# A change to a kernel

A Trainium2 kernel in Tile. Each change is traced through the code before it is run; then its result is given, and at the end why.

## The inputs

The reference program's inputs, by name, type and shape:

~~~text
x: float32 [4096, 256]
adj: int32 [4096, 4096]
L0_gnn_W1: float32 [8, 256, 32]
L0_gnn_a1: float32 [8, 64]
L0_gnn_W2: float32 [8, 256, 32]
L0_gnn_a2: float32 [8, 64]
L1_gnn_w_qkv: float32 [256, 768]
L1_gnn_w_proj: float32 [256, 256]
L1_gnn_b_proj: float32 [256]
L1_gnn_w1: float32 [256, 1024]
L1_gnn_b1: float32 [1024]
L1_gnn_w2: float32 [1024, 256]
L1_gnn_b2: float32 [256]
L1_gnn_g1: float32 [256]
L1_gnn_be1: float32 [256]
L1_gnn_g2: float32 [256]
L1_gnn_be2: float32 [256]
~~~

## The kernel

This version passes the check below. Parts that the changes do not touch are left out, as marked.

~~~python
from contextlib import ExitStack
import concourse.bass as bass
import concourse.tile as tile
from concourse import mybir
from concourse.masks import make_identity
from concourse._compat import with_exitstack
F32 = mybir.dt.float32
BF = mybir.dt.bfloat16
F16 = mybir.dt.float16
F8 = mybir.dt.float8e4
I32 = mybir.dt.int32
I8 = mybir.dt.int8
# ... lines 13 to 19 left out
P = 128
# ... lines 21 to 45 left out
):
    nc = tc.nc
    N, D = x.shape
    H, _, O = gat_w1.shape
    F = w1.shape[1]
    NT = N // P
    DC = D // P
    FC = F // P
    NB = 512
    NNB = N // NB
# ... lines 56 to 59 left out
    VW = 3 * O
# ... lines 61 to 74 left out
    KR = 2 * H + 1
# ... lines 76 to 87 left out
    with tc.tile_pool(name="ps_x", bufs=4, space=PSUM) as ps_x:
        for q in range(NT // 4):
# ... lines 90 to 93 left out
            for c in range(DC):
                pt = ps_x.tile([P, NB], F32, name="pt")
# ... lines 96 to 105 left out
    def to_rows(dst, cols, k, ps_pool):
        for q in range(NT // 8):
            pr = ps_pool.tile([KR, 8, P], BF, name="pr", tag="turn")
# ... lines 109 to 129 left out
    def row_peaks(peak, t, v, score, ps_pool, pool):
        part = pool.tile([P, H, NNB], F32, name="part")
        for w in range(NNB):
            cols = slice(w * NB, (w + 1) * NB)
# ... lines 134 to 141 left out
    def shift_rows(peak, tops, ps_pool, pool):
        cols = pool.tile([P, NT, KR], BF, name="shift_cols")
# ... lines 144 to 171 left out
    def gat_layer(src_t, dst_t, w, a, first):
        with ExitStack() as layer:
            prep = layer.enter_context(tc.tile_pool(name="prep", bufs=1))
# ... lines 175 to 197 left out
            terms = prep.tile([P, NT, 2 * H], F32, name="terms")
            steep = prep.tile([P, NT, H], F32, name="steep")
            mean = prep.tile([P, DC], F32, name="mean")
            with ExitStack() as scope:
                rows = scope.enter_context(tc.tile_pool(name="rows", bufs=3))
                work = scope.enter_context(tc.tile_pool(name="peak_work", bufs=2))
                once = scope.enter_context(tc.tile_pool(name="peak_once", bufs=1))
                ps_t = scope.enter_context(tc.tile_pool(name="ps_t", bufs=2, space=PSUM))
# ... lines 206 to 231 left out
                for t in range(NT):
                    v = load_rows(rows, t, first)
                    if first:
                        if t % 2 == 0:
                            stage = work.tile([P, NT, 2 * P], BF, name="stage")
                        for q in range(NT // 8):
                            pt = ps_t.tile([P, 8, P], BF, name="pv", tag="turn")
# ... lines 239 to 258 left out
            work = layer.enter_context(tc.tile_pool(name="gat_work", bufs=2))
# ... lines 260 to 262 left out
            ps_m = layer.enter_context(tc.tile_pool(name="ps_m", bufs=2, space=PSUM))
            v_sb = new_values(vals, "v_sb")
            for t in range(NT):
                pv = ps_m.tile([P, NB], F32, name="misc")
# ... lines 267 to 288 left out
            for nb in range(NNB):
                cols = slice(nb * NB, (nb + 1) * NB)
# ... lines 291 to 295 left out
                for c in range(DC):
                    num = tail.tile([P, NB], F32, name="num")
                    den = tail.tile([P, NB], F32, name="den")
                    for hp in range(c * HC // 2, (c + 1) * HC // 2):
                        slope = work.tile([P, 2, NB], F32, name="slope")
                        for j in range(2):
                            h = 2 * hp + j
                            pr = ps_m.tile([P, NB], F32, name="misc")
# ... lines 304 to 375 left out
                    nc.vector.scalar_tensor_tensor(
                        half, num, 0.0, half, op0=ALU.max, op1=ALU.add
                    )
                    nc.vector.tensor_tensor(
                        dst_t[:, c, cols], half, src_t[:, c, cols], op=ALU.add
# ... lines 381 to 412 left out
    def layer_norm(xs, gamma, beta, ps_pool):
# ... lines 414 to 427 left out
        for c in range(DC):
            nc.vector.tensor_tensor(cen[:, c, :], cen[:, c, :], dev, op=ALU.mult)
            nc.vector.tensor_scalar(
# ... lines 431 to 435 left out
                op1=ALU.add,
# ... lines 437 to 441 left out
    ) as ps_q:
        wq_sb = qkv_w.tile([P, DC, 3 * D], F32, name="wq_sb")
        nc.sync.dma_start(wq_sb, w_qkv.rearrange("(c p) e -> p c e", p=P))
        for nb in range(NNB):
            cols = slice(nb * NB, (nb + 1) * NB)
            nc.sync.dma_start(x_spill[nb], feat_a[:, :, cols])
            hn = layer_norm(feat_a[:, :, cols], g1_sb, be1_sb, ps_q)
            for s, to in ((0, q_t), (1, k_t)):
                for c in range(DC):
# ... lines 451 to 459 left out
                    if s == 0:
                        nc.scalar.mul(to[:, c, cols], pq, SCALE)
                    else:
                        nc.vector.tensor_copy(to[:, c, cols], pq)
            for t in range(TB):
                pv = ps_q.tile([P, NB], F32, name="misc")
                for k in range(DC):
                    nc.tensor.matmul(
                        pv[:, :D],
# ... lines 469 to 473 left out
                put_values(v_sb, nb * TB + t, pv[:, :D])
    def head(t, h):
        return t[h % HC * O : (h % HC + 1) * O, h // HC, :]
    with ExitStack() as scope:
        rows = scope.enter_context(tc.tile_pool(name="t_rows", bufs=3))
        work = scope.enter_context(tc.tile_pool(name="t_peak_work", bufs=2))
        once = scope.enter_context(tc.tile_pool(name="t_peak_once", bufs=1))
        ps_p = scope.enter_context(tc.tile_pool(name="t_ps_p", bufs=3, space=PSUM))
        ps_t = scope.enter_context(tc.tile_pool(name="t_ps_t", bufs=2, space=PSUM))
        peak = once.tile([P, NT, H], F32, name="t_peak")
        for t in range(NT):
            v = load_rows(rows, t, False)
            to_bias(v, ALU.is_equal)
            def add_qk(ps, h, cols):
                nc.tensor.matmul(
                    ps,
                    head(q_t, h)[:, t * P : (t + 1) * P],
                    head(k_t, h)[:, cols],
# ... lines 492 to 495 left out
        top = once.tile([P, NT, H], F32, name="t_top")
# ... lines 497 to 499 left out
    work = ctx.enter_context(tc.tile_pool(name="t_work", bufs=2))
# ... lines 501 to 503 left out
    ps_m = ctx.enter_context(tc.tile_pool(name="t_ps_m", bufs=2, space=PSUM))
    for nb in range(NNB):
        cols = slice(nb * NB, (nb + 1) * NB)
# ... lines 507 to 510 left out
        for c in range(DC):
            den = ln.tile([P, NB], F32, name="t_den", tag="dev")
            for hp in range(c * HC // 2, (c + 1) * HC // 2):
                av = ps_a.tile([P, NB], F32, name="av")
                for mt in range(NT):
                    ps = ps_s.tile([P, 2, NB], F32, name="ps")
                    for j in range(2):
                        nc.tensor.matmul(
                            ps[:, j, :],
                            select[:, 2 * hp + j, :],
                            shift[:, cols],
# ... lines 522 to 532 left out
                    for j in range(2):
                        h = 2 * hp + j
                        nc.tensor.matmul(
                            ps[:, j, :],
                            head(k_t, h)[:, mt * P : (mt + 1) * P],
                            head(q_t, h)[:, cols],
# ... lines 539 to 547 left out
        for c in range(DC):
# ... lines 549 to 557 left out
            nc.vector.scalar_tensor_tensor(
                res[:, c, :], res[:, c, :], bp_sb[:, c : c + 1], pp, op0=ALU.add, op1=ALU.add
            )
        hn = layer_norm(res, g2_sb, be2_sb, ps_m)
        HB = NB // 2
# ... lines 563 to 606 left out
class Checks:
# ... lines 608 to 612 left out
    def column(self, rows=P):
        self.n += 1
        return self.ok[:rows, self.n - 1 : self.n]
    def below(self, pool, values, bound):
        top = pool.tile([P, 1], F32, name="check_top", tag="check_top")
        self.nc.vector.tensor_reduce(
            top, values, AX.XY if len(values.shape) == 3 else AX.X, ALU.max,
# ... lines 620 to 622 left out
    def above(self, pool, values, bound):
        low = pool.tile([values.shape[0], 1], F32, name="check_low", tag="check_low")
        self.nc.vector.tensor_reduce(low, values, AX.X, ALU.min)
        self.nc.vector.tensor_scalar(
            self.column(values.shape[0]), low, bound, None, op0=ALU.is_ge
# ... lines 628 to 630 left out
TILES = ((8, 8, 8, 8), (8, 8, 8, 8))
def block_starts(tiles):
    return [sum(tiles[:i]) for i in range(len(tiles))]
class Rows:
    def __init__(self, nc, blocks, tiles):
        self.nc, self.blocks, self.tiles = nc, blocks, tiles
    def load(self, to, at, cols=slice(None)):
        end = at + to.shape[1]
        for block, start, n in zip(self.blocks, block_starts(self.tiles), self.tiles):
            a, b = max(at, start), min(end, start + n)
            if a < b:
                self.nc.sync.dma_start(
                    to[:, a - at : b - at, :],
                    block[(a - start) * P : (b - start) * P, cols].rearrange(
                        "(t p) d -> p t d", p=P
                    ),
                )
@with_exitstack
def graph_attention(
# ... lines 650 to 652 left out
    rows,
# ... lines 654 to 657 left out
    rows_p,
    ident_f,
    handed,
):
    nc = tc.nc
    N = adj.shape[0]
    H, D, O = weights[0][0].shape
    DC = D // P
    NT = N // P
    NL = len(weights)
    STARTS = [block_starts(tiles) for tiles in TILES]
    BT = max(max(tiles) for tiles in TILES)
    W = BT * P
    HB = 512
    NW = W // HB
    G = 4
    PER = HB // P
    NG = NT // G
    V1 = O + 1
    VW = 2 * V1
    dram = ctx.enter_context(tc.tile_pool(name="g_dram", bufs=1, space=DRAM))
    s_d = [dram.tile([H, N], F32, name=f"s_d{l}") for l in range(NL)]
    keep = ctx.enter_context(tc.tile_pool(name="g_keep", bufs=1))
    some = ctx.enter_context(tc.tile_pool(name="g_some", bufs=2))
# ... lines 682 to 684 left out
    ep = ctx.enter_context(tc.tile_pool(name="g_ep", bufs=1))
# ... lines 686 to 690 left out
    vst = [keep.tile([P, G, H, 2 * VW], F16, name=f"vst{q}") for q in range(NG)]
    def turn_bank(shape, dtype):
        return ps.tile(shape, dtype, name="turn", tag="turn", bufs=2)
    spare = []
    def spare_bank():
        spare.append(0)
        return ps.tile([P, 512], F32, name=f"bank{(len(spare) - 1) % 6}")
# ... lines 698 to 702 left out
    pt = turn_bank([P, HB], F32)
    nc.tensor.matmul(pt[:, 0:2], once, tiny, start=True, stop=True)
    nc.vector.tensor_scalar(checks.column(), pt[:, 0:1], 2.0**-20, None, op0=ALU.is_equal)
    bits = keep.tile([P, P], F16, name="g_bits")
    seen = keep.tile([P, 3], F32, name="g_seen")
    for at, pattern in ((0, 0x38), (32, 0x8000), (64, 0x3880), (96, 0x80)):
        nc.vector.memset(bits[at : at + 32].bitcast(U16), pattern)
    pt = turn_bank([P, P], F16)
    nc.tensor.transpose(pt, bits, ident_h)
    for k, pattern in enumerate((0x38, 0x8000, 0x3880)):
        nc.vector.tensor_scalar(
            seen[:, k : k + 1], pt[:, 32 * k : 32 * k + 1].bitcast(U16), float(pattern), None,
# ... lines 715 to 719 left out
    def mask_load(nb, c, i, r=None):
        if r is None:
            r = rows_p.tile([P, 2, G * P], I32, name="g_adj", bufs=3)
        at = STARTS[0][nb] * P + i * 2 * P
        nc.sync.dma_start(
            r,
            adj[at : at + 2 * P, c * G * P : (c + 1) * G * P].rearrange("(k r) m -> k r m", r=2),
        )
        loaded[nb, c, i] = r
    def mask_clip(nb, c, i, load=True):
        v = rows_p.tile([P, G * P, 2], F8, name="adj_8", bufs=5)
        nc.vector.tensor_scalar(
            v.rearrange("p m r -> p r m"),
            loaded.pop((nb, c, i)),
            1.0,
            -(2.0**-30),
            op0=ALU.min,
            op1=ALU.max,
            saturate=False,
        )
# ... lines 740 to 746 stand in the diff
            if nb == 0:
                masks.setdefault((0, 0), []).append(built[nb, c])
        v = clipped.pop((nb, c, i))
# ... lines 750 to 755 stand in the diff
            w = STARTS[0][nb] // PER + i // 2
# ... lines 757 to 762 stand in the diff
        for i in range(NW):
            nc.sync.dma_start(
                b[:, i].rearrange("p g n -> p (g n)").bitcast(U8), mask_d[first + i][c]
            )
        masks.setdefault((l, nb), []).append(b)
    class Layer:
        pass
    layers = []
    coming_rows = {}
    def weights_load(l):
        w, a = weights[l]
        L = Layer()
        L.a_sb = ep.tile([P, H, 2, O], F32, name="e_terms")
        nc.sync.dma_start(
            L.a_sb.rearrange("p h s o -> p (h s o)"), spread(a, [[0, P], [1, H * 2 * O]])
        )
        L.w_ext = keep.tile([P, DC, D + 2 * H], F32, name="g_w_ext")
        for c in range(DC):
            nc.sync.dma_start(
                L.w_ext[:, c, 0:D].rearrange("p (h o) -> p h o", o=O),
                w[:, c * P : (c + 1) * P, :].rearrange("h p o -> p h o"),
            )
        L.terms = keep.tile([P, 2, NT, H], F32, name=f"g_terms{l}")
        L.negd = L.terms[:, 1]
        L.r = keep.tile([P, NT, H], F32, name=f"g_r{l}")
        L.tops = keep.tile([P, NT], F32, name=f"g_tops{l}")
        L.ft = {}
        layers.append(L)
    def weights_steps(l):
        L = layers[l]
        values_ = L.w_ext[:, :, 0:D]
        terms = L.w_ext[:, :, D:].rearrange("p c (k h) -> p c k h", k=2)
        held = {}
        def step_times(k):
            wa = some.tile([P, H, 2, V1], F32, name="g_prod").rearrange("p h i v -> p (h i v)")
            held[k] = wa[:, : DC * D].rearrange("p (c h o) -> p c h o", c=DC, o=O)
            nc.vector.tensor_tensor(
                held[k],
                values_.rearrange("p c (h o) -> p c h o", o=O),
                L.a_sb[:, :, k, :].unsqueeze(1).to_broadcast([P, DC, H, O]),
                op=ALU.mult,
            )
        def step_sums(k):
            nc.vector.tensor_reduce(terms[:, :, k, :], held.pop(k), AX.X, ALU.add)
        def step_ends():
            nc.vector.tensor_scalar(terms[:, :, 1, :], terms[:, :, 1, :], -1.0, None, op0=ALU.mult)
            nc.vector.tensor_scalar(values_, values_, UP, None, op0=ALU.mult)
        steps = []
# ... lines 811 to 839 stand in the diff
                    L.ft[q][:, c, t * P : (t + 1) * P],
                    L.w_ext[:, c, :],
# ... lines 842 to 854 stand in the diff
            if l == 0 and q != 1:
                if t == 0:
                    held["prods"] = ep.tile([P, G, H, 2, V1], F32, name="ev_broad")
                prod = held[t] = held["prods"][:, t]
            else:
                prod = held[t] = some.tile([P, H, 2, V1], F32, name="g_prod")
            by_head = big.rearrange("p i h -> p h i").unsqueeze(3)
            nc.vector.tensor_tensor(
                prod[:, :, :, :O],
                pv[:, :D].rearrange("p (h o) -> p h o", o=O).unsqueeze(2).to_broadcast([P, H, 2, O]),
                by_head.to_broadcast([P, H, 2, O]),
                op=ALU.mult,
            )
            nc.vector.tensor_scalar(prod[:, :, :, O:], by_head, UP, None, op0=ALU.mult)
        def split(t):
            part = held.pop(t).rearrange("p h i v -> p h (i v)")
            halves = vst[q][:, t].rearrange("p h (k v) -> p h k v", k=2)
            if first or t % 2 == 1:
                nc.scalar.copy(halves[:, :, 0, :], part)
# ... lines 874 to 895 stand in the diff
            (L.tops, VALUE_MAX * UP),
            (L.negd, DST_MAX),
            (L.r.rearrange("p t h -> p (t h)"), R_MAX),
        ):
            checks.below(some, values_, bound)
    later = []
    def take(n):
        return [step for _ in range(min(n, len(later))) for step in later.pop(0)]
    def s_fetch(l, nb, p):
        s_b = s_p.tile([P, 2, W], F32, name="s_b")
        first, n = STARTS[l][nb] * P, TILES[l][nb] * P
        for j in range(2):
            row = s_d[l][2 * p + j : 2 * p + j + 1, first : first + n]
            nc.sync.dma_start(s_b[:, j, :n], spread(row, [[0, P], [1, n]]))
        return s_b
    def apart(i):
        l, nb, p, g = groups[i]
        return l > 0 and i < len(groups) - NG and g in ((6,), (1, 6))[p % 2]
    def compare(i):
        l, nb, p, g = groups[i]
        L, s_b = layers[l], s_of[l, nb, p]
        t8 = s8[i] = t_p.tile([P, 2, NW, G, HB], F8, name="t8")
        more = (7, 11, 15, 23, 27, 31) if l == 0 else (3, 7, 11, 15, 19, 23, 27)
        if apart(i):
            u8[i] = [rows_p.tile([P, NW, G, HB], F8, name="g_adj", bufs=3) for j in range(2)]
        def step(k):
            mt = g * G + k
            for j in range(2):
                to = t8[:, j, :, k, :]
                s = s_b[:, j, :].rearrange("p (w n) -> p w n", n=HB)
                negd = L.negd[:, mt, 2 * p + j : 2 * p + j + 1]
                if (j == 1 or mt in more) and not (i == 0 and k == 0):
                    nc.scalar.activation(to.bitcast(I8), s, AF.Sign, bias=negd, scale=-1.0)
                else:
                    nc.vector.tensor_scalar(
                        to, s, negd, -1.0, op0=ALU.is_ge, op1=ALU.mult, saturate=False
                    )
        def mask():
            both = t8.rearrange("p j w g n -> p j (w g n)").bitcast(I32)
            m32 = masks[l, nb][g].rearrange("p w g n -> p (w g n)").bitcast(I32)
            for j, u in enumerate(u8.get(i, ())):
                nc.vector.scalar_tensor_tensor(
                    u.rearrange("p w g n -> p (w g n)").bitcast(I32),
                    t8[:, j].rearrange("p w g n -> p (w g n)").bitcast(I32),
                    -1, m32, op0=ALU.bitwise_xor, op1=ALU.bitwise_and,
                )
            nc.vector.scalar_tensor_tensor(
                both, m32.unsqueeze(1).to_broadcast(list(both.shape)), SIGNS, both,
                op0=ALU.bitwise_or, op1=ALU.bitwise_and,
            )
        return [lambda k=k: step(k) for k in range(G)] + [mask]
    def pair_end(l, nb, p, ev):
        L = layers[l]
        n = TILES[l][nb]
        first = STARTS[l][nb]
# ... lines 951 to 956 stand in the diff
        rest = by_head[:, :, :, VW:]
        def block(name, last):
            return ep.tile([P, BT, 2, last], F32, name=name)[:, :n]
        def step_load():
            held["x"] = block("e_x", O)
            rows[l].load(held["x"].rearrange("p t j o -> p t (j o)"), first, cols)
        def step_add():
            nc.vector.tensor_tensor(
                sums[:, :, :VW], sums[:, :, :VW], sums[:, :, VW:], op=ALU.add
            )
            held["y"], held["ex"] = rest[:, :, :, :V1], rest[:, :, :, V1 : V1 + O]
        def step_scale():
            nc.vector.tensor_tensor(
                held["y"],
                by_head[:, :, :, V1:VW],
                L.r[:, at, 2 * p : 2 * p + 2].unsqueeze(3).to_broadcast(wide),
                op=ALU.mult,
            )
        def step_subtract():
            y = held["y"]
            nc.vector.tensor_tensor(y, y, by_head[:, :, :, :V1], op=ALU.subtract)
        def step_invert():
            y = held["y"]
            checks.above(ep, y[:, :, :, O].rearrange("p t j -> p (t j)"), GAT_DEN_MIN)
            held["inv"] = ep.tile([P, BT, 2], F32, name="e_inv")[:, :n]
            nc.vector.reciprocal(held["inv"], y[:, :, :, O])
        def step_divide():
            z = held["z"] = held["y"][:, :, :, :O]
            nc.vector.tensor_tensor(
                z, z, held["inv"].unsqueeze(3).to_broadcast([P, n, 2, O]), op=ALU.mult
            )
        def step_exp():
            nc.scalar.activation(held["ex"], held["z"], AF.Exp)
        def step_below():
            ex = held["ex"]
            nc.vector.tensor_scalar(ex, ex, 1.0, -1.0, op0=ALU.min, op1=ALU.add)
# ... lines 993 to 998 stand in the diff
            nc.sync.dma_start(
                rows[l + 1].blocks[nb][:, cols].rearrange("(t p) d -> p t d", p=P),
                x.rearrange("p t j o -> p t (j o)"),
# ... lines 1002 to 1008 stand in the diff
        for l in range(NL)
        for nb in range(len(TILES[l]))
        for p in range(H // 2)
        for g in range(NG)
    ]
    per_block = H // 2 * NG
    turns = {}
    own = [(0, c, k) for c in range(NG) for k in range(2 * NW)]
    for c in range(2, NG):
        turns[c - 2] = own[2 * NW * c : 2 * NW * (c + 1)]
    for nb in range(1, len(TILES[0])):
        units = [(nb, c, k) for c in range(NG) for k in range(2 * NW)]
        since = max(NG - 2, (nb - 1) * per_block - 4)
        until = nb * per_block - 4
        for u, unit in enumerate(units):
            turns.setdefault(since + u * (until - since) // len(units), []).append(unit)
    coming = own[: 2 * 2 * NW] + [u for i in sorted(turns) for u in turns[i]]
    prepared = {i: (0, i + 2) for i in range(NG - 2)}
    for l in range(1, NL):
        start = l * len(TILES[0]) * per_block
        for q in range(NG):
            prepared[start + q + (-6 if q < NG - 2 else -3)] = (l, q)
    s_of = {}
    s8, u8 = {}, {}
    def following(l, nb):
        if nb + 1 < len(TILES[l]):
            return l, nb + 1
        return (l + 1, 0) if l + 1 < NL else None
    def load_ahead(n):
        for _ in range(min(n, len(coming))):
            mask_load(*coming.pop(0))
    def fetches(i):
        l, nb, p, g = groups[i]
# ... lines 1042 to 1045 left out
        if g == 5 and l + 1 < NL and nb + 1 == len(TILES[l]) and p + 1 == H // 2:
# ... lines 1047 to 1050 left out
    def begin():
        weights_load(0)
        rows_ahead(0, 0)
        rows_ahead(0, 1)
        units = own[: 2 * 2 * NW]
        del coming[: len(units)]
        for k, u in enumerate(units):
            place = None
            if 3 <= k < 7:
                place = mask_p.tile([P, 2, G * P], I32, name="mask")
            elif k == 7:
                place = t_p.tile([P, 2, G * P], I32, name="t8")
            mask_load(*u, place)
        def clip(k):
# ... lines 1065 to 1099 stand in the diff
        for step in compare(0):
            step()
        for k in range(4, len(units)):
            turn(k)
            mask_clip(*ahead[k - 4])
        for step in compare(1):
            step()
    ev = acc = None
    ordered = {mybir.EngineType.PE, mybir.EngineType.Activation, mybir.EngineType.DVE}
    ctx.enter_context(tc.manual_schedule(engines=ordered))
    with tc.manual_schedule(engines=ordered | {mybir.EngineType.SP}):
        begin()
    for i, (l, nb, p, g) in enumerate(groups):
        if l + 1 < NL and nb == 1 and p == 0 and g == NG - 1:
            weights_load(l + 1)
        fetches(i)
        side = []
        def beside(steps, since, until):
# ... lines 1118 to 1131 stand in the diff
            beside(steps[-1:], 0.96, 1.0)
        if l + 1 < NL and nb == 1 and p == 1 and g < 5:
            if g == 0:
                coming_weights = weights_steps(l + 1)
            beside([coming_weights.pop(0)], 0.3, 0.6)
# ... lines 1137 to 1143 stand in the diff
        beside([lambda u=u: mask_clip(*u) for u in clips], 0.1, 1.0)
        beside(take(4 if l > 0 and nb == 0 and p == 0 else 1), 0.1, 1.0)
        side.sort(key=lambda step: step[0])
        t8, others = s8.pop(i), u8.pop(i, None)
        tiles = TILES[l][nb]
        if g == 0:
            banks = -(-2 * tiles // 3)
            acc = [ps.tile([P, 512], F32, name=f"bank{k}") for k in range(banks)]
            place = []
            for n in range(tiles):
                spots = [divmod(2 * n + j, 3) for j in range(2)]
                place.append([(k, r * 2 * VW) for k, r in spots])
            until = [max(n for n in range(tiles) for k, _ in place[n] if k == b) for b in range(banks)]
            opened = set()
        if g == NG - 1:
            ev = ep.tile([P, 2 * BT, 2 * VW], F32, name="ev_broad")
        for n in range(tiles):
            w, at = n // PER, slice(n % PER * P, (n % PER + 1) * P)
            for m in range(G):
# ... lines 1163 to 1166 left out
                todo = [
                    (k, acc[k][:, o : o + 2 * VW], s_of_m[j], heads[:, j])
                    for j, (k, o) in enumerate(place[n])
                ]
                (k_0, o_0), (k_1, _) = place[n]
                if others:
                    todo = []
                    for j, (k, o) in enumerate(place[n]):
                        to = acc[k][:, o : o + 2 * VW].rearrange("p (k v) -> p k v", k=2)
                        over = heads[:, j].rearrange("p (k v) -> p k v", k=2)[:, :, :V1]
                        todo.append((k, to[:, :, :V1], s_of_m[j], over))
                        todo.append((k, to[:, :, V1:], others[j][:, w, m, at], under[:, j]))
                elif k_0 == k_1:
                    to = acc[k_0][:, o_0 : o_0 + 4 * VW].rearrange(
                        "p (j k v) -> p j k v", j=2, k=2
                    )
                    todo.append((k_0, to[:, :, :, V1:], mask_of_m, under))
                else:
                    for j, (k, o) in enumerate(place[n]):
                        to = acc[k][:, o : o + 2 * VW].rearrange("p (k v) -> p k v", k=2)
                        todo.append((k, to[:, :, V1:], mask_of_m, under[:, j]))
                for at_, (k, to, left, right) in enumerate(todo):
                    last = g == NG - 1 and m == G - 1 and until[k] == n
# ... lines 1190 to 1195 stand in the diff
                        a, b = 3 * k, min(3 * k + 3, 2 * tiles)
                        nc.scalar.copy(
# ... lines 1198 to 1204 stand in the diff
    for step in take(len(later)):
        step()
DEN_MIN = 1e-20
DEN_MAX = 1e20
class Norms:
    def __init__(self, nc, pool, small, ident, vectors):
        self.nc, self.small, self.ident = nc, small, ident
        self.vectors = vectors
        self.sb = {
            name: pool.tile([P, src.shape[0] // P], F32, name=f"n_{name}")
            for name, src in vectors.items()
        }
        self.eps = pool.tile([P, 1], F32, name="n_eps")
        nc.vector.memset(self.eps, LN_EPS)
    def load(self):
        nc = self.nc
        for name, src in self.vectors.items():
            with nc.allow_non_contiguous_dma(reason="one small vector"):
                nc.sync.dma_start(self.sb[name], src.rearrange("(c p) -> p c", p=P))
    def mean(self, xs):
        nc = self.nc
        TB, D = xs.shape[1:]
        mean = self.small.tile([P, TB], F32, name="n_mean")
        nc.vector.tensor_reduce(mean, xs, AX.X, ALU.add)
# ... lines 1229 to 1246 left out
    def normed(self, res, xs, mean, dev):
        nc = self.nc
        nc.vector.reciprocal(dev, dev)
        for t in range(xs.shape[1]):
            nc.vector.tensor_scalar(
# ... lines 1252 to 1255 left out
                op0=ALU.add,
                op1=ALU.mult,
            )
    def turned(self, hn, c, res, pt, which):
        nc = self.nc
        for t in range(res.shape[1]):
            nc.tensor.transpose(
                pt[:, t * P : (t + 1) * P], res[:, t, c * P : (c + 1) * P], self.ident
            )
        nc.scalar.activation(
            hn[:, c, :],
            pt,
# ... lines 1268 to 1271 left out
class Ahead:
    def __init__(self, nc, norms, rows, stage_p, rows_p, w_qkv):
        self.nc, self.norms, self.rows = nc, norms, rows
        self.stage_p, self.rows_p, self.w_qkv = stage_p, rows_p, w_qkv
        self.D = w_qkv.shape[0]
        self.xs, self.hn, self.held = {}, {}, {}
    def weights(self, bank=None):
        self.norms.load()
        self.w = []
        for c in range(self.D // P):
            self.w.append(self.rows_p.tile([P, self.w_qkv.shape[1]], F32, name="g_adj", bufs=3))
            self.nc.sync.dma_start(self.w[c], self.w_qkv[c * P : (c + 1) * P, :])
    def load(self, nb, pool=None):
        if pool is None:
            self.xs[nb] = self.rows_p.tile([P, 4, self.D], F32, name="g_rows")
        else:
            self.xs[nb] = pool.tile([P, 4, self.D], F32, name="u_x")
        self.rows.load(self.xs[nb], 4 * nb)
    def moments(self, nb):
        square = self.rows_p.tile([P, self.D], F32, name="adj_8", bufs=5)
        self.held[nb] = self.norms.moments(self.xs[nb], square)
    def normed(self, nb):
        self.norms.normed(self.xs[nb], self.xs[nb], *self.held.pop(nb))
    def turned(self, nb, c, pt):
        if c == 0:
            self.hn[nb] = self.stage_p.tile([P, self.D // P, 512], F32, name="g_ft", tag="stage")
        self.norms.turned(self.hn[nb], c, self.xs[nb], pt, 1)
    def steps(self):
        def mean(nb):
            self.held[nb] = [self.norms.mean(self.xs[nb])]
        def squares(nb):
            square = self.rows_p.tile([P, self.D], F32, name="adj_8", bufs=5)
            self.held[nb].append(self.norms.squares(self.xs[nb], self.held[nb][0], square))
        def roots():
            for nb in range(2):
                self.norms.root(self.held[nb][1], self.D)
        all_ = [(0, self.weights)]
        for at, step in ((0, self.load), (1, mean), (2, squares)):
            all_ += [(at, lambda bank, nb=nb, step=step: step(nb)) for nb in range(2)]
        all_.append((3, lambda bank: roots()))
        all_ += [(5 + nb, lambda bank, nb=nb: self.normed(nb)) for nb in range(2)]
        all_ += [(7, lambda bank, c=c: self.turned(0, c, bank())) for c in range(self.D // P)]
        return all_
@with_exitstack
def unshifted_transformer(
# ... lines 1317 to 1319 left out
    rows,
# ... lines 1321 to 1330 left out
):
    nc = tc.nc
    N, D = out.shape
    DC = D // P
    F = w1.shape[1]
    FC = F // P
    NT = N // P
    NB = 512
    NNB = N // NB
# ... lines 1340 to 1342 left out
    O = P // HC
# ... lines 1344 to 1355 left out
    with ExitStack() as scope:
        vals = scope.enter_context(tc.tile_pool(name="u_vals", bufs=1))
        k_st = vals.tile([P, DC * HC, N], F16, name="u_k")
        v_sb = vals.tile([P, NT, D], F32, name="u_v")
        blocks = scope.enter_context(tc.tile_pool(name="u_blocks", bufs=2))
        masks = scope.enter_context(tc.tile_pool(name="u_masks", bufs=5))
        block_tiles = {}
        def stack(to, i, order, cols):
            for a, kind in enumerate(order):
                if kind is None:
                    continue
                first = half_d[i, kind, 0, 0:1, cols]
                nc.sync.dma_start(
                    to[a * O : (a + 1) * O],
                    spread(first, [[N, O], [O * N, DC * HC], [1, NB]]),
                )
        def load_queries(nb):
            q_st = blocks.tile([P, DC * HC, NB], F16, name="u_q")
            stack(q_st, 0, (0, 1, 0, 1), slice(nb * NB, (nb + 1) * NB))
            block_tiles[nb] = q_st, []
        def load_chunk(nb, k):
# ... lines 1377 to 1381 left out
            block_tiles[nb][1].append(b)
        with ExitStack() as qkv:
            hv = qkv.enter_context(tc.tile_pool(name="u_hv", bufs=3))
            ps_q = qkv.enter_context(tc.tile_pool(name="u_ps_q", bufs=8, space=PSUM))
# ... lines 1386 to 1388 left out
            for nb in range(2, 6):
                ahead.load(nb, u_x)
            for nb in range(NNB):
                cols = slice(nb * NB, (nb + 1) * NB)
                hn = ahead.hn.pop(nb)
                if nb == 1:
                    for later_nb in range(6, NNB):
                        ahead.load(later_nb, u_x)
                if nb + 1 < NNB:
                    for c in range(DC):
                        ahead.turned(nb + 1, c, ps_q.tile([P, NB], F32, name="misc"))
# ... lines 1400 to 1402 left out
                for i in (1, 0):
                    halves = hv.tile([P, 2, DC, NB], F16, name="u_halves")
                    for c in range(DC):
# ... lines 1406 to 1414 left out
                        nc.scalar.copy(halves[:, 0, c, :], pq)
# ... lines 1416 to 1418 left out
                    for kind in range(2):
                        nc.sync.dma_start(
                            half_d[i, kind, :, :, cols].rearrange("c p n -> p c n"),
                            halves[:, kind],
                        )
                for t in range(TB):
                    pv = ps_q.tile([P, NB], F32, name="misc")
                    for k in range(DC):
                        nc.tensor.matmul(
                            pv[:, :D],
# ... lines 1429 to 1433 left out
                    nc.scalar.copy(v_sb[:, nb * TB + t, :], pv[:, :D])
                for b in (nb - 1,) if nb + 1 < NNB else (nb - 1, nb):
                    if b >= 0:
                        at = slice(b * NB, (b + 1) * NB)
# ... lines 1438 to 1442 left out
                if 2 <= nb < 2 + NT // MC:
                    load_chunk(0, nb - 2)
        pools.close()
        work = scope.enter_context(tc.tile_pool(name="u_work", bufs=10))
# ... lines 1447 to 1472 left out
        def four(to, lefts, es, part, first, last):
            at = slice(part * NB // PARTS, (part + 1) * NB // PARTS)
            for j in range(HC):
                nc.tensor.matmul(
                    to[j * O : (j + 1) * O, at],
                    lefts[j],
                    es[j // 2][:, j % 2, at],
                    start=first and part == 0,
                    stop=last and part == PARTS - 1,
                )
        def weigh(nb, c, mt, es, part):
            if mt == 0 and part == 0:
# ... lines 1485 to 1487 left out
            four(sums_of["av"], lefts, es, part, mt == 0, mt == NT - 1)
            if mt == NT - 1 and part == PARTS - 1:
                num = tail.tile([P, NB], F32, name="u_num", bufs=2)
                nc.scalar.copy(num, sums_of["av"])
# ... lines 1492 to 1494 left out
        def total(nb, c, mt, both, part):
            if mt == 1 and part == 0:
                sums_of["dn"] = ps_a.tile([P, NB], F32, name="u_dn")
            four(sums_of["dn"], [ones] * HC, both, part, mt == 1, mt == NT - 1)
            if mt == NT - 1 and part == PARTS - 1:
                quad_end(nb, c)
        def quad_end(nb, c):
            at = nb * DC + c
            den = tail.tile([P, NB], F32, name="u_den")
            nc.scalar.copy(den, sums_of["dn"])
# ... lines 1505 to 1513 left out
        units = [(nb, c, mt) for nb in range(NNB) for c in range(DC) for mt in range(NT)]
# ... lines 1515 to 1517 left out
        def ready(step, i, es):
            waiting.extend(
                [lambda part=part: step(*units[i], es, part) for part in range(PARTS)]
# ... lines 1521 to 1523 left out
        for i in range(len(units) + 5):
            for u in range(HC // 2):
                if i < len(units):
# ... lines 1527 to 1531 left out
                    es_of.setdefault(i, []).append(weights(*units[i], u))
                    if i % 2 == 1 and not alone(mt):
                        both = work.tile([P, 2, NB], F32, name="u_both", bufs=6)
                        nc.gpsimd.tensor_tensor(both, es_of[i - 1][u], es_of[i][u], op=ALU.add)
                        both_of.setdefault(i, []).append(both)
                if u == 0 and 0 <= i - 2 < len(units):
                    ready(weigh, i - 2, es_of[i - 2])
                if u == 1 and i - 4 in both_of:
                    ready(total, i - 4, both_of.pop(i - 4))
# ... lines 1541 to 1543 left out
                for _ in range(min(count, len(waiting))):
                    waiting.pop(0)()
            if i % 2 == 0 and later:
                later.pop(0)()
        assert not waiting
        while later:
            later.pop(0)()
    with ExitStack() as scope:
# ... lines 1552 to 1554 left out
        ps_m = scope.enter_context(tc.tile_pool(name="u_ps_m", bufs=8, space=PSUM))
# ... lines 1556 to 1564 left out
        inside = big.tile(list(dens.shape), F32, name="u_inside")
# ... lines 1566 to 1600 left out
        first = rows_of(0)
# ... lines 1602 to 1606 left out
        def turned(res_n):
            hn = ln.tile([P, DC, NB], F32, name="ln_cols")
            for c in range(DC):
                norms.turned(hn, c, res_n, ps_m.tile([P, NB], F32, name="misc"), 2)
# ... lines 1611 to 1613 left out
        for nb in range(NNB):
# ... lines 1615 to 1672 left out
):
    nc = tc.nc
    N, D = x.shape
    flags = ctx.enter_context(tc.tile_pool(name="flags", bufs=1))
    count = flags.tile([1, 1], I32, name="unsafe")
    with ExitStack() as scope:
        dram = scope.enter_context(tc.tile_pool(name="layers_d", bufs=1, space=DRAM))
        rows = [Rows(nc, [x], [N // P])]
        for l, tiles in enumerate(TILES):
            blocks = [
# ... lines 1683 to 1688 left out
        some = scope.enter_context(tc.tile_pool(name="checks_p", bufs=1))
# ... lines 1690 to 1696 left out
        rows_p = pools.enter_context(tc.tile_pool(name="g_rows", bufs=2, side="right"))
# ... lines 1698 to 1705 left out
        held = some.tile([P, 1], F32, name="held")
# ... lines 1707 to 1725 left out
def kernel(**inputs):
# ... lines 1727 to 1733 left out
    for name in _INS:
        a = _np.ascontiguousarray(inputs[name])
        arrays[f"in_{name}_dram"] = a
        args.append(
            nc.dram_tensor(
# ... lines 1739 to 1741 left out
    for i, (shape, dtype) in enumerate(_OUTS):
        dt = _mybir.dt.from_np(_np.dtype(dtype))
        args.append(nc.dram_tensor(f"out_{i}_dram", shape, dt, kind="ExternalOutput").ap())
# ... lines 1745 to 1749 left out
~~~

## The check

Each version is built for the chip and then run in the instruction-level simulator with its race detector on. The run must end, and the outputs must be finite and agree with the reference within bounds. A version can fail by a data race, a semaphore race, a deadlock, NaN or inf, wrong values, a read of memory that it has not written, or a refusal by the build. The simulator fills memory that was never written with NaN and refuses most reads of bytes that still belong to an earlier tile. Tile gives a tile its slot at its first write; tiles of one tag take their slots in the order in which the code first writes them, while other ready work may be reordered; a deadlock over slots is found when the kernel is built. The race detector takes semaphore waits and drains, with what follows from them, as order. Queue order serves between TensorE's matmuls and transposes, except in the row-tile case below; on another engine it does not order a compute instruction's write after an earlier compute instruction's read, whatever the distance. It also counts as data races, when nothing orders them, two engines on one PSUM bank and 32-partition quadrant, reads included; two matmuls from different row tiles of one tiling mode into one bank and quadrant; and two Pool instructions in which different Q7 cores both read or both write the same 16 partitions, the cores being counted from each operand's start partition. A wait on an engine's compute instruction covers its earlier compute instructions. Most reads of SBUF or PSUM bytes last written under another tensor's name are refused, padding included.

## Change 1, to the kernel above

~~~diff
--- before.py
+++ after.py
@@ -740,7 +740,8 @@
         clipped[nb, c, i] = v.rearrange("p m r -> p (m r)").bitcast(F16)
         if load:
             load_ahead(1)
-    def mask_turn(nb, c, i):
+    turned = {}
+    def turn_out(nb, c, i):
         if i == 0:
             pool, name = (mask_p, "mask") if nb == 0 else (stage_p, "stage")
             built[nb, c] = pool.tile([P, NW, G, HB], F8, name=name)
@@ -750,6 +751,9 @@
         pt = turn_bank([P, G, P], F16)
         for m in range(G):
             nc.tensor.transpose(pt[:, m, :], v[:, m * P : (m + 1) * P], ident_h)
+        turned[nb, c, i] = pt
+    def turn_in(nb, c, i):
+        pt = turned.pop((nb, c, i))
         to = built[nb, c][:, i // 2].bitcast(U16)
         nc.scalar.activation(to[:, :, i % 2 * P : (i % 2 + 1) * P], pt.bitcast(U16), AF.Copy)
         if i % 2 == 1:
@@ -757,6 +761,9 @@
             nc.sync.dma_start(
                 mask_d[w][c], built[nb, c][:, i // 2].rearrange("p g n -> p (g n)").bitcast(U8)
             )
+    def mask_turn(nb, c, i):
+        turn_out(nb, c, i)
+        turn_in(nb, c, i)
     def mask_fetch(l, nb, c):
         b = mask_p.tile([P, NW, G, HB], F8, name="mask")
         first = STARTS[l][nb] // PER
@@ -811,29 +818,29 @@
         for k in range(2):
             steps += [lambda k=k: step_times(k), lambda k=k: step_sums(k)]
         return steps + [step_ends]
-    def rows_ahead(l, q):
+    def rows_ahead(l, q, width=D):
         if q < NG:
-            coming_rows[l, q] = rows_p.tile([P, G, D], F32, name="g_rows")
-            rows[l].load(coming_rows[l, q], G * q)
+            r = coming_rows[l, q] = rows_p.tile([P, G, D], F32, name="g_rows")
+            rows[l].load(r[:, :, :width], G * q, slice(0, width))
     def preparation(l, q, bank, first=False):
         L = layers[l]
         held = {}
-        def features(c):
+        def features_out(c):
             if c == 0:
                 L.ft[q] = stage_p.tile([P, DC, HB], F32, name="g_ft", tag="stage")
-            pt = bank()
+            pt = held["f", c] = bank()
             for t in range(G):
                 nc.tensor.transpose(
                     pt[:, t * P : (t + 1) * P], coming_rows[l, q][:, t, c * P : (c + 1) * P], ident_f
                 )
-            nc.scalar.copy(L.ft[q][:, c, :], pt)
             if c == DC - 1:
                 del coming_rows[l, q]
-                if (l > 0 or q > 1) and (l == 0 or q + 1 != NG - 2):
+                if (l > 0 or q > 1) and (l == 0 or q + 1 < NG - 2):
                     rows_ahead(l, q + 1)
-        def values(t):
-            at = G * q + t
-            pv = bank()
+        def features_in(c):
+            nc.scalar.copy(L.ft[q][:, c, :], held.pop(("f", c)))
+        def values_out(t):
+            pv = held["v", t] = bank()
             for c in range(DC):
                 nc.tensor.matmul(
                     pv[:, : D + 2 * H],
@@ -842,13 +849,16 @@
                     start=(c == 0),
                     stop=(c == DC - 1),
                 )
-            nc.scalar.copy(
-                L.terms[:, :, at, :], pv[:, D : D + 2 * H].rearrange("p (k h) -> p k h", k=2)
-            )
+        def values_in(t):
+            at = G * q + t
+            pv = held.pop(("v", t))
             big = some.tile([P, 2, H], F32, name="g_big", bufs=4)
             for i, scale in enumerate((-1.0, -LRELU)):
                 nc.scalar.activation(big[:, i, :], pv[:, D + H : D + 2 * H], AF.Exp, scale=scale)
             nc.scalar.activation(L.r[:, at, :], pv[:, D : D + H], AF.Exp, scale=LRELU - 1.0)
+            nc.scalar.copy(
+                L.terms[:, :, at, :], pv[:, D : D + 2 * H].rearrange("p (k h) -> p k h", k=2)
+            )
             nc.vector.tensor_reduce(
                 L.tops[:, at : at + 1], pv[:, :D], AX.X, ALU.max, apply_absolute_value=True
             )
@@ -874,22 +884,21 @@
             else:
                 nc.vector.tensor_copy(halves[:, :, 0, :], part)
             nc.gpsimd.tensor_tensor(halves[:, :, 1, :], part, halves[:, :, 0, :], op=ALU.subtract)
-        def term_rows():
-            pr = bank()[: G * H, :P]
+        def term_rows_out():
+            pr = held["r"] = bank()[: G * H, :P]
             nc.tensor.transpose(
                 pr, L.terms[:, 0, G * q : G * (q + 1)].rearrange("p t h -> p (t h)"), ident_f
             )
+        def term_rows_in():
             sr = some.tile([G * H, P], F32, name="g_sr", bufs=1)
-            nc.scalar.copy(sr, pr)
+            nc.scalar.copy(sr, held.pop("r"))
             for t in range(G):
                 at = (G * q + t) * P
                 nc.sync.dma_start(s_d[l][:, at : at + P], sr[t * H : (t + 1) * H])
-        steps = [lambda c=c: features(c) for c in range(DC)]
-        for t in range(G):
-            steps.append(lambda t=t: values(t))
-            if t > 0:
-                steps.append(lambda t=t: split(t - 1))
-        return steps + [term_rows, lambda: split(G - 1)]
+        features = [(lambda c=c: features_out(c), lambda c=c: features_in(c)) for c in range(DC)]
+        values = [(lambda t=t: values_out(t), lambda t=t: values_in(t)) for t in range(G)]
+        splits = [lambda t=t: split(t) for t in range(G)]
+        return features, values, splits, (term_rows_out, term_rows_in)
     def check_values(l):
         L = layers[l]
         for values_, bound in (
@@ -951,6 +960,7 @@
         at = slice(first, first + n)
         cols = slice(2 * p * O, (2 * p + 2) * O)
         held = {}
+        keeps = l + 1 < NL and first + n == NT and p + 1 == H // 2
         wide = [P, n, 2, V1]
         sums = ev[:, : 2 * n]
         by_head = sums.rearrange("p (t j) v -> p t j v", j=2)
@@ -993,6 +1003,20 @@
         def step_above():
             ex = held["ex"]
             nc.vector.scalar_tensor_tensor(ex, held["z"], 0.0, ex, op0=ALU.max, op1=ALU.add)
+        def step_out_and_keep():
+            x, ex = held["x"], held["ex"]
+            for k in range(n // G):
+                to = coming_rows[l + 1, first // G + k][:, :, cols]
+                nc.vector.tensor_tensor(
+                    to.rearrange("p t (j o) -> p t j o", j=2),
+                    x[:, k * G : (k + 1) * G], ex[:, k * G : (k + 1) * G], op=ALU.add,
+                )
+                nc.sync.dma_start(
+                    rows[l + 1].blocks[nb][k * G * P : (k + 1) * G * P, cols].rearrange(
+                        "(t p) d -> p t d", p=P
+                    ),
+                    to,
+                )
         def step_out():
             x = held["x"]
             nc.vector.tensor_tensor(x, x, held["ex"], op=ALU.add)
@@ -1002,7 +1026,8 @@
             )
         later.extend([
             [step_load, step_add], [step_scale], [step_subtract], [step_invert, step_divide],
-            [step_exp], [step_below, step_above], [step_out],
+            [step_exp], [step_below, step_above],
+            [step_out_and_keep if keeps else step_out],
         ])
     groups = [
         (l, nb, p, g)
@@ -1065,35 +1090,36 @@
             mask_clip(*units[k], load=False)
         def turn(k):
             mask_turn(*units[k])
-        first, second = (preparation(0, q, spare_bank, True) for q in range(2))
-        for step in first[:DC] + second[:DC]:
-            step()
+        def both(use):
+            use[0]()
+            use[1]()
+        (f_0, v_0, part_0, row_0), (f_1, v_1, part_1, row_1) = (
+            preparation(0, q, spare_bank, True) for q in range(2)
+        )
+        for use in f_0 + f_1:
+            both(use)
         for step in weights_steps(0):
             step()
-        del first[:DC], second[:DC]
-        value = [[steps[k] for k in (0, 1, 3, 5)] for steps in (first, second)]
-        part = [[steps[k] for k in (2, 4, 6, 8)] for steps in (first, second)]
-        row = [steps[7] for steps in (first, second)]
-        for step in value[0][:2]:
-            step()
+        for use in v_0[:2]:
+            both(use)
         for k in range(2):
             clip(k)
-            value[0][2 + k]()
-        row[0]()
+            both(v_0[2 + k])
+        both(row_0)
         for k in range(4):
-            value[1][k]()
-            part[0][k]()
+            both(v_1[k])
+            part_0[k]()
             if k < 2:
                 clip(2 + k)
             if k > 1:
-                part[1][k - 2]()
-        row[1]()
+                part_1[k - 2]()
+        both(row_1)
         s_of[0, 0, 0] = s_fetch(0, 0, 0)
         rows_ahead(0, 2)
         for k in range(4):
             turn(k)
             if k < 2:
-                part[1][2 + k]()
+                part_1[2 + k]()
             clip(4 + k)
         load_ahead(3)
         ahead = turns[0]
@@ -1118,14 +1144,32 @@
             for k, step in enumerate(steps):
                 side.append((since + (until - since) * (k + 0.5) / len(steps), step))
         made = prepared.get(i)
-        if i + 1 in prepared and prepared[i + 1][0] > 0:
-            if prepared[i + 1][1] in (0, NG - 2):
-                rows_ahead(*prepared[i + 1])
+        if i + 1 in prepared and prepared[i + 1][0] > 0 and prepared[i + 1][1] == 0:
+            rows_ahead(*prepared[i + 1])
+        if l > 0 and (nb, p, g) == (0, 0, 0):
+            for q in (NG - 2, NG - 1):
+                rows_ahead(l, q, D - 2 * O)
+        turning = list(turns.get(i, ()))
         if made:
-            steps = preparation(*made, lambda: turn_bank([P, 512], F32))
+            features, values, splits, term_rows = preparation(
+                *made, lambda: turn_bank([P, 512], F32)
+            )
+            uses = list(features)
+            own_turns = [
+                (lambda u=u: turn_out(*u), lambda u=u: turn_in(*u)) for u in turning
+            ]
+            turning = []
+            for k in range(2):
+                uses += own_turns[2 * k : 2 * k + 2] + values[2 * k : 2 * k + 2]
+            uses.append(term_rows)
+            slot = 0.9 / len(uses)
+            for k, use in enumerate(uses):
+                side.append(((k + 0.5) * slot, use[0]))
+                side.append(((k + 1.1) * slot, use[1]))
+                if use in values:
+                    side.append(((k + 2.6) * slot, splits[values.index(use)]))
             if made[1] == NG - 1:
-                steps.append(lambda: check_values(made[0]))
-            beside(steps, 0.0, 0.9)
+                side.append((0.99, lambda: check_values(made[0])))
         if i + 2 < len(groups):
             steps = compare(i + 2)
             beside(steps[:-1], 0.25 if made else 0.0, 0.95)
@@ -1137,7 +1181,7 @@
         if i >= len(groups) - NG:
             mine = [step for at, step in handed if at == g]
             beside([lambda step=step: step(lambda: turn_bank([P, HB], F32)) for step in mine], 0.0, 0.9)
-        beside([lambda u=u: mask_turn(*u) for u in turns.get(i, ())], 0.0, 0.9)
+        beside([lambda u=u: mask_turn(*u) for u in turning], 0.0, 0.9)
         clips = turns.get(i + 2, ()) if i >= NG - 2 else turns.get(i + 1, ())
         if i == NG - 2:
             clips = turns.get(i + 1, []) + clips
@@ -1190,6 +1234,10 @@
                     last = last and all(k != other[0] for other in todo[at_ + 1 :])
                     nc.tensor.matmul(to, left, right, start=k not in opened, stop=last)
                     opened.add(k)
+                while side and side[0][0] * tiles * G < n * G + m + 1 and not (
+                    n == tiles - 1 and m == G - 1
+                ):
+                    side.pop(0)[1]()
             if g == NG - 1:
                 for k in range(banks):
                     if until[k] == n:
@@ -1198,7 +1246,7 @@
                             ev[:, a:b].rearrange("p s v -> p (s v)"),
                             acc[k][:, : (b - a) * 2 * VW],
                         )
-            while side and (n == tiles - 1 or side[0][0] * tiles < n + 1):
+            while side and n == tiles - 1:
                 side.pop(0)[1]()
         if g == NG - 1:
             pair_end(l, nb, p, ev)
~~~

### Trace

1. Hunks in order.
- `mask_turn` splits into `turn_out` (transposes into a `turn` bank, bufs=2) and `turn_in` (ScalarE copy to `built`, DMA to `mask_d`); `turned` holds the bank.
- `rows_ahead` gains `width`; the chained-load condition changes to `q + 1 < NG - 2`.
- `features`, `values` and `term_rows` each split into an out part (bank fill) and an in part (evacuation). The `L.terms` copy moves behind the three Exp activations.
- `preparation` returns four groups instead of one step list.
- `pair_end` gains `keeps` and `step_out_and_keep`, which writes the last columns of `coming_rows` and DMAs from there.
- `begin` is rewritten for the new return value.
- The main loop has new `rows_ahead` calls, new `side` times, mask turns merged into `uses`, and a drain of `side` in the `m` loop.

2. Sizes. `TILES` gives 8 tiles per block and four blocks, so NT=32, G=4, NG=8, W=1024, HB=512, NW=2. Three spots of 2*VW = 4(O+1) columns share a 512-column bank, so O=32 fits (396 columns). H=8 and DC=2 are taken as likely; step 7 repeats the count for another DC. A full pair uses 6 accumulator banks beside 2 `turn` banks.

3. Can the `turn` tag hold too many live banks? Use k is filled at `(k + 0.5) * slot` and evacuated at `(k + 1.1) * slot`; use k+1 is filled at `(k + 1.5) * slot`. So the in part of k precedes the out part of k+1 and one bank is live. The sort on `step[0]` keeps that order. In `begin`, `both` runs each pair back to back. No slot cycle arises here.

4. Are mask turns dropped? `own_turns[2 * k : 2 * k + 2]` for k=0,1 takes four. `prepared` holds i=0..5 for layer 0, and `turns[c - 2] = own[2 * NW * c : ...]` gives exactly four units for i=0..5. For nb=1, `since` is 6, so nothing is added below i=6. Layer 1 starts at 128 and is prepared at 122..127, 131 and 132; mask turns end before group 92. No unit is lost.

5. Splits and `g_prod`. A split runs at `(k + 2.6) * slot`, after the value evacuations at k+1.1 and k+2.1 and before k+3.1. With two buffers this holds. The last split with eleven uses lies at 12.6*0.9/11 = 1.03; the drain in the `m` loop never reaches it, but `while side and n == tiles - 1` runs it at the group's end. The next preparation's `prods` therefore comes after it. `check_values` at 0.99 needs terms written by 0.83. Closed.

6. Does each reader of `L.terms` still follow its writer? One reader is `compare(i + 2)`, whose `step(k)` takes `negd = L.negd[:, mt, 2 * p + j : 2 * p + j + 1]` with `mt = g * G + k`, and `L.negd = L.terms[:, 1]`. The writer is `values_in(t)`: `nc.scalar.copy(L.terms[:, :, at, :], ...)` with `at = G * q + t`. At i=0, `prepared[0] = (0, 2)`, so q=2, and group 2 is l=0, nb=0, p=0, g=2. Thus the comparison reads columns 8..11, exactly those that this preparation writes, and nothing wrote them before: `begin` prepares only q=0 and q=1.
Times of the reads: `beside(steps[:-1], 0.25 if made else 0.0, 0.95)` with four steps gives 0.25 + 0.7*(k+0.5)/4 = 0.3375, 0.5125, 0.6875, 0.8625.
Times of the writes: `uses` is f0, f1, turn0, turn1, v0, v1, turn2, turn3, v2, v3, row, eleven entries, slot 0.0818. The in part of v0 (k=4) lies at 5.1*0.0818 = 0.417; v1 at 0.499; v2 (k=8) at 0.745; v3 at 0.826.
So the read of column 8 (0.3375) precedes its write (0.417), and the read of column 10 (0.6875) precedes its write (0.745). Columns 9 and 11 come in time.

7. Does anything save this order? The drain pops sorted times: 0.3375*32 = 10.8, so that step is issued after the matmuls with `n * G + m + 1` = 11; 0.417*32 = 13.3 is issued at 14. The code therefore traces the read first. A dependency tracker finds no earlier writer of column 8; it can only order the later copy behind the read. `manual_schedule` also names Activation and DVE as `ordered`. Before the change the eleven steps at (k+0.5)*0.0818 placed values 0..3 at 0.205, 0.286, 0.45 and 0.61, all ahead of their comparisons, so the inserted turns and the delayed evacuation cause it. With DC=1, slot 0.09 gives v0 at 4.1*0.09 = 0.369, still late; a larger DC is later still. The finding does not depend on DC.

8. What does the read return? `L.terms` comes from `keep`, allocated once per layer by `name=f"g_terms{l}"`; no memset of it is printed. Column 8 of `g_terms0` has no writer before this read, so it is unwritten memory. Both branches take it: j=0 as a DVE pointer scalar, j=1 as the ScalarE `bias`. Neither operand kind is illegal, so nothing in the operands makes the build object.

9. Layer 1 for comparison: no turns, seven uses, slot 0.1286. The in parts of v0..v3 at k=2..5 lie at 0.399, 0.527, 0.656 and 0.784. For q=0..5 at groups 122..127, `compare(i + 2)` reads column sets prepared at least four groups earlier or of the old layer. Group 128+q is compared at 126+q, and preparation at 122+q precedes it. For q=6 the comparison is at 132 and preparation at 131; for q=7, 133 and 132. Layer 1 is sound.

10. `step_out_and_keep`: at group 128 `rows_ahead(l, q, D - 2 * O)` loads q=6,7, with 192 columns written by p=0..2. The pair's `later` list has seven entries; `take(4)` at 128 and again at 129 reaches the last one, before the features of q=6 at 131. `first // G + k` is 6 and 7, matching the keys. The DMA fills columns 0..191 and the add fills 192..255, so all 256 are written before the transpose. q=5 was popped at 127, so both `g_rows` slots can be reused.

11. Weighing. The row keeping, bank lifetimes and merged turns hold. The comparison of group 2 reads `g_terms0` column 8 before `values_in(0)` of q=2 writes it, on every schedule and early in the run. A read of never-written bytes is forecast as the first failure; the NaN they hold, or wrong masks from it, would only be the consequence.

Verdict before the run: it reads memory that it has not written, or goes out of bounds (chance of passing: 4 in 100).

### Result

The version read memory that it had not written, or went out of bounds.

~~~text
RuntimeError: Attempt to read data for sbuf tensor g_terms0_172 (id: 31) accessed memory that's uninitialized
~~~

## Trying a fix

Step 6 found this fault: `g_terms0_172` in the message is the tile `g_terms0`, whose columns 8 and 10 `compare(i + 2)` reads through `negd` at 0.3375 and 0.6875. A repair must put every comparison behind its `values_in`; moving the comparisons keeps the merged uses.

~~~diff
--- before.py
+++ after.py
@@ -1173,5 +1173,5 @@
         if i + 2 < len(groups):
             steps = compare(i + 2)
-            beside(steps[:-1], 0.25 if made else 0.0, 0.95)
+            beside(steps[:-1], 0.5 if made else 0.0, 0.95)
             beside(steps[-1:], 0.96, 1.0)
         if l + 1 < NL and nb == 1 and p == 1 and g < 5:
~~~

The comparisons move to 0.556, 0.669, 0.781 and 0.894, behind the writes at 0.417, 0.499, 0.745 and 0.826, and stay ahead of the mask step at 0.98. Groups 0 to 5 share these times, and layer 1 only gains distance. No tile is added. The smallest margin is 0.036, for column 10, more than one `m` step of 32. What remains is a fault that the early stop hid, in the row keeping; none shows in the printed lines. Chance of passing: 87 in 100.

The patched version passed the check.

The run confirms that the comparisons now follow their writes; it was not made on a chip. The patch cures the fault and keeps the whole change. It gives up the early comparisons, also in layer 1's preparing groups, where step 9 found the old window sound. The forecast's write times rest on the guess DC=2, and the pass shows no hidden fault in the row keeping.

## Why change 1 failed

The deciding rule comes from the code and the message: the sorted side list sets the trace order, and a read traced ahead of its writer gets no dependency on it. Bytes without an earlier writer count as uninitialized.

The 0.25 window stood in the passing kernel too. It was sound there only because the value steps, each filling and evacuating its bank in one call, came earlier in the list.

A chip would compare against leftover SBUF bytes and likely leave wrong comparison results in `t8` (not run).

The trace in hindsight. The forecast of the failure was right. Step 6 decided it by setting the write times against the comparison times; step 8 tied the read to a tensor without another writer.

Step 5 is false where it says "The last split with eleven uses lies at 12.6*0.9/11 = 1.03". The last value is k=9 (k=10 is the row transpose), so the split lies at 11.6*0.9/11 = 0.949. As 0.949*32 = 30.4, the drain in the `m` loop does reach it, at count 31.

DC=2 and H=8 were guesses; step 7 covered other DC. The pass of the patched version, with the row keeping of step 10 and the merged turns unchanged, agrees with step 11 that these hold.

To carry over. When work in a timed side list is split or interleaved, recompute the issue position of each writer against every reader placed in the same list, column by column, including readers whose own window was not edited.
